# A change to a kernel

A Trainium2 kernel in raw Bass. Each change is traced through the code before it is run; then its result is given, and at the end why.

## The inputs

From the reference program:

~~~python
kernel_name = 'mk_adj_resnorm_d1_adj_r2_607cfe'
_drawn_inputs = setup_inputs
def setup_inputs(seed: int=0):
    np.random.seed(seed)
    _w = jnp.asarray
    def _rec_inputs():
        import jax
        import jax.numpy as jnp
        _gk = jax.random.key(seed)
        x = -0.0002928 + 1 * jax.random.normal(jax.random.fold_in(_gk, 1), (16, 512, 256), jnp.float32)
        _a = jax.random.bernoulli(jax.random.fold_in(_gk, 2), 0.0078125, (16, 512, 512))
        _a = jnp.logical_or(_a, jnp.eye(512, dtype=bool))
        adj = _a.astype(jnp.int32)
        return (x, adj)
    x, adj = _rec_inputs()
    def _L0_gnn_setup():
        import jax, jax.numpy as jnp
        import numpy as np
        B, N, D = (8, 512, 256)
        NH = 8
        DK = D // NH
        key = jax.random.key(seed)
        ks = jax.random.split(key, 6)
        x = jax.random.normal(ks[0], (B, N, D), dtype=jnp.float32)
        adj = jax.random.randint(ks[1], (B, N, N), 0, 2, dtype=jnp.int32)
        adj = jnp.maximum(adj, jnp.eye(N, dtype=jnp.int32)[None])
        s = 1.0 / np.sqrt(D)
        Wq = jax.random.normal(ks[2], (D, D), dtype=jnp.float32) * s
        Wk = jax.random.normal(ks[3], (D, D), dtype=jnp.float32) * s
        Wv = jax.random.normal(ks[4], (D, D), dtype=jnp.float32) * s
        Wo = jax.random.normal(ks[5], (D, D), dtype=jnp.float32) * s
        return {'x': x, 'adj': adj, 'Wq': Wq, 'Wk': Wk, 'Wv': Wv, 'Wo': Wo}
    _L0_gnn_all = _L0_gnn_setup()
    _L0_gnn_in = {k: v for k, v in _L0_gnn_all.items() if k in ('Wq', 'Wk', 'Wv', 'Wo')}
    del _L0_gnn_all
    return {'x': x, 'adj': adj, 'L0_gnn_Wq': _L0_gnn_in['Wq'], 'L0_gnn_Wk': _L0_gnn_in['Wk'], 'L0_gnn_Wv': _L0_gnn_in['Wv'], 'L0_gnn_Wo': _L0_gnn_in['Wo']}
def setup_inputs(seed=0):
    import zlib
    import numpy as np
    out = dict(_drawn_inputs(seed))
    spreads = {}
    factors = {}
    for name, (base, spread) in spreads.items():
        noise = np.random.default_rng([zlib.crc32(name.encode()), seed]).standard_normal(out[name].shape)
        drawn = base * np.exp(spread * noise) if base else spread * noise
        out[name] = jnp.asarray(drawn.astype(out[name].dtype))
    for name, factor in factors.items():
        out[name] = (out[name] * factor).astype(out[name].dtype)
    return out
~~~

## The kernel

This version passes the check below. Parts that the changes do not touch are left out, as marked.

~~~python
from contextlib import ExitStack
import concourse.bass as bass
from concourse import mybir
F32 = mybir.dt.float32
F32R = mybir.dt.float32r
BF16 = mybir.dt.bfloat16
I32 = mybir.dt.int32
ALU = mybir.AluOpType
ACT = mybir.ActivationFunctionType
B, N, D, H = 16, 512, 256, 8
DK = D // H
P = 128
NT = N // P
KT = D // P
HG = P // DK
G = H // HG
TILES = H * NT
ROWS = 3 * DK
# ... lines 19 to 22 left out
QUADS = TILES // HG
SLOTS = 4
SEEDED = (0, 1, 2, 3, 4, 5)
AHEAD = 2
ST_BANKS = 3
# ... lines 28 to 30 left out
LEAD = 8
class Batch:
    def __init__(self, off):
        self.off = off
    def plus(self, n):
        return Batch(self.off + n)
    @property
    def parity(self):
        return self.off % 2
    @property
    def exists(self):
        return 0 <= self.off < B
    def count(self, per_batch, k):
        return self.off * per_batch + k
# ... lines 45 to 47 left out
    def index(self):
# ... lines 49 to 60 left out
def wait(eng, sem, value):
    if value > 0:
        eng.wait_ge(sem, value)
def wait_apart(eng, sem, value, passed):
    if value > 0:
        eng.wait_ge(sem, value).then_inc(passed, 1)
# ... lines 67 to 77 left out
EXTRA = [(0, "den", 1, 0, -1), (0, "pv", 0, 0, 0), (1, "max_t", 1, 0, 0), (1, "x_t", 0, 0, 2), (3, "pv", 0, 1, 0),
         (4, "out", 0, 0, -1), (7, "out", 0, 1, -1), (8, "out", 1, 0, -1), (8, "out", 1, 1, -1), (8, "x_t", 1, 0, 2),
         (10, "pv", 0, 2, 0), (10, "pv", 0, 3, 0), (11, "qk", 0, 0, 2), (12, "qk", 0, 1, 2), (13, "qk", 1, 0, 2),
         (14, "qk", 1, 1, 2), (15, "pv", 1, 0, 0), (17, "den", 0, 0, 0), (17, "max_t", 0, 0, 1), (17, "pv", 1, 1, 0),
         (19, "v", 0, 0, 1), (20, "v", 0, 1, 1), (22, "v", 1, 0, 1), (23, "v", 1, 1, 1), (24, "pv", 1, 2, 0),
         (25, "qk", 2, 0, 2), (26, "pv", 1, 3, 0), (27, "qk", 2, 1, 2), (28, "qk", 3, 0, 2), (31, "qk", 3, 1, 2)]
EXTRA_FIRST = [(7, "x_t", 0, 0, 2), (8, "x_t", 1, 0, 2), (11, "qk", 0, 0, 2), (12, "qk", 0, 1, 2),
               (13, "qk", 1, 0, 2), (14, "qk", 1, 1, 2), (20, "qk", 2, 0, 2), (23, "qk", 2, 1, 2),
               (29, "qk", 3, 0, 2)]
EXTRA_SECOND = [(-1, "x_t", 0, 0, 2), (-1, "x_t", 1, 0, 2), (-1, "qk", 3, 1, 1), (-1, "v", 0, 0, 1),
                (-1, "v", 0, 1, 1), (-1, "v", 1, 0, 1), (-1, "v", 1, 1, 1), (11, "qk", 0, 0, 2), (12, "qk", 0, 1, 2),
                (13, "qk", 1, 0, 2), (14, "qk", 1, 1, 2), (16, "max_t", 0, 0, 1), (25, "qk", 2, 0, 2),
                (27, "qk", 2, 1, 2), (28, "qk", 3, 0, 2), (31, "qk", 3, 1, 2)]
# ... lines 91 to 98 stand in the diff
                (12, "qk", 0, 2), (15, "qk", 1, 2), (16, "rows", 0, -1), (17, "max_t", 0, 1), (20, "v", 0, 1),
                (22, "rows", 1, -1), (23, "rows", 2, -1), (24, "v", 1, 1), (27, "qk", 2, 2), (28, "rows", 3, -1),
                (31, "qk", 3, 2)]
SCALAR_EXTRA_FIRST = [(-1, "x_t", 0, 2), (11, "x_t", 1, 2), (12, "qk", 0, 2), (14, "qk", 1, 2), (25, "qk", 2, 2)]
SCALAR_EXTRA_SECOND = [(-1, "x_t", 0, 2), (-1, "x_t", 1, 2), (-1, "v", 0, 1), (-1, "v", 1, 1), (2, "qk", 3, 1),
                       (12, "qk", 0, 2), (14, "qk", 1, 2), (17, "max_t", 0, 1), (28, "qk", 2, 2), (31, "qk", 3, 2)]
SCALAR_EXTRA_LAST = [(-1, "evac", 1, -1), (1, "max_t", 1, 0), (12, "evac", 0, 0), (21, "rows", 0, -1),
                     (25, "rows", 1, -1), (28, "rows", 2, -1), (29, "rows", 3, -1)]
SCALAR_EXTRA_END = [(0, "evac", 1, -1), (9, "rows", 0, -1)]
# ... lines 108 to 114 stand in the diff
                (12, "mask", 1, 2), (13, "mean", 0, -1), (13, "qk", 0, 2), (15, "shift", 0, -1), (15, "qk", 1, 2),
                (17, "turn", 0, 0), (17, "invert", 0, 0), (18, "spread", 0, 0), (24, "mask", 2, 2),
                (25, "mask", 3, 2), (31, "qk", 2, 2), (31, "qk", 3, 2)]
VECTOR_EXTRA_FIRST = [(10, "x_t", 0, 2), (11, "x_t", 1, 2), (12, "mask", 0, 2), (12, "mask", 1, 2), (13, "qk", 0, 2),
                      (17, "mask", 2, 2), (19, "qk", 1, 2), (28, "mask", 3, 2)]
VECTOR_EXTRA_SECOND = [(-1, "x_t", 0, 2), (-1, "x_t", 1, 2), (3, "qk", 2, 1), (5, "qk", 3, 1), (12, "qk", 0, 2),
                       (12, "mask", 0, 2), (12, "mask", 1, 2), (15, "qk", 1, 2), (23, "mask", 2, 2),
                       (28, "mask", 3, 2), (31, "qk", 2, 2), (31, "qk", 3, 2)]
VECTOR_EXTRA_LAST = [(-1, "turn", 1, -1), (1, "invert", 1, -1), (1, "spread", 1, -1), (8, "out", 0, -1),
                     (8, "stats", 0, -1), (9, "out", 1, -1), (11, "stats", 1, -1), (16, "turn", 0, 0),
                     (16, "mean", 0, -1), (18, "shift", 0, -1), (20, "invert", 0, 0), (26, "spread", 0, 0),
                     (26, "attn", 0, 0)]
VECTOR_EXTRA_END = [(-1, "turn", 1, -1), (2, "invert", 1, -1), (7, "spread", 1, -1), (7, "attn", 1, -1),
# ... lines 128 to 130 left out
TABLES = {"EXTRA": (EXTRA_FIRST, EXTRA_SECOND, EXTRA, EXTRA_LAST, EXTRA_END),
          "SCALAR_EXTRA": (SCALAR_EXTRA_FIRST, SCALAR_EXTRA_SECOND, SCALAR_EXTRA, SCALAR_EXTRA_LAST, SCALAR_EXTRA_END),
          "GPSIMD_EXTRA": (GPSIMD_EXTRA_FIRST, GPSIMD_EXTRA_SECOND, GPSIMD_EXTRA, GPSIMD_EXTRA_LAST, GPSIMD_EXTRA_END),
          "VECTOR_EXTRA": (VECTOR_EXTRA_FIRST, VECTOR_EXTRA_SECOND, VECTOR_EXTRA, VECTOR_EXTRA_LAST, VECTOR_EXTRA_END),
          "SYNC_JOBS": (SYNC_JOBS_FIRST, SYNC_JOBS_SECOND, SYNC_JOBS, SYNC_JOBS_LAST, SYNC_JOBS_END)}
def graph_attention(nc, x, adj, wq, wk, wv, wo, out):
    with ExitStack() as ctx:
        def sb(name, shape, dt):
            return ctx.enter_context(nc.sbuf_tensor(name, shape, dt))
        def psum(name):
            return ctx.enter_context(nc.psum_tensor(name, [P, 512], F32))
        def sem(name):
            return ctx.enter_context(nc.semaphore(name))
        w_o = sb("w_o", [P, KT, D], F32)
        w_hi = {n: sb(f"w_hi_{n}", [P, KT, D], F32R) for n in "qkv"}
# ... lines 146 to 151 stand in the diff
        adj_in = sb("adj_in", [P, NT // 2, N], I32)
        y = sb("y", [P, NT, D], F32)
        mask = [sb(f"mask{p}", [P, NT, N], BF16) for p in range(2)]
        mask_t = [sb(f"mask_t{p}", [P, NT, N], BF16) for p in range(2)]
        x_hi = [sb(f"x_hi{p}", [P, KT, N], F32R) for p in range(2)]
        x_lo = [sb(f"x_lo{p}", [P, KT, N], F32R) for p in range(2)]
        hi = [sb(f"hi_{n}{g}", [P, N], F32R) for g in range(G) for n in "qk"]
        lo = [sb(f"lo_{n}{g}", [P, N], F32R) for g in range(G) for n in "qk"]
        q_pack = [sb(f"q_pack{p}", [P, H, N], F32R) for p in range(2)]
        k_pack = [sb(f"k_pack{p}", [P, H, N], F32R) for p in range(2)]
        v_sb = [sb(f"v_sb{p}", [P, NT, D], F32) for p in range(2)]
        row_max = [sb(f"row_max{p}", [P, G, HG, NT], F32) for p in range(2)]
        neg_max = [sb(f"neg_max{g}", [HG * NT, P], F32R) for g in range(G)]
        probs_t = sb("probs_t", [P, SLOTS, HG, N], F32)
        probs_sum = [sb(f"probs_sum{g}", [P, HG, N], F32) for g in range(G)]
        den_t = sb("den_t", [P, N], F32)
        inv_t = sb("inv_t", [P, N], F32)
        inv_den = sb("inv_den", [P, N // DK], F32)
        attn_t = [sb(f"attn_t{g}", [P, N], F32) for g in range(G)]
        stats = sb("stats", [P, NT, 6], F32)
        mean_var = sb("mean_var", [P, NT, 2], F32)
        var_eps = sb("var_eps", [P, NT], F32)
        rstd = sb("rstd", [P, NT], F32)
        shift = sb("shift", [P, NT], F32)
        ps_s = [psum(f"ps_s{i}") for i in range(2)]
        ps_st = [psum(f"ps_st{i}") for i in range(ST_BANKS)]
        ps_pv = psum("ps_pv")
        ps_short = [psum(f"ps_short{i}") for i in range(2)]
        w_loaded = {n: sem(f"w_{n}_loaded") for n in "qkvo"}
# ... lines 181 to 187 stand in the diff
        bits_set = sem("bits_set")
        x_t_ready = sem("x_t_ready")
        qk_ready = sem("qk_ready")
        max_t_ready = sem("max_t_ready")
        v_ready = sem("v_ready")
        out_ready = sem("out_ready")
        scores_ready = sem("scores_ready")
# ... lines 195 to 203 stand in the diff
        max_copied = sem("max_copied")
        v_copied = sem("v_copied")
        pv_copied = sem("pv_copied")
        probs_ready = sem("probs_ready")
        consts_made = sem("consts_made")
        mask_made = sem("mask_made")
        mask_turned = [sem(f"mask_turned{p}") for p in range(2)]
# ... lines 211 to 213 left out
        max_done = sem("max_done")
        den_turned = sem("den_turned")
        den_inverted = sem("den_inverted")
        inv_den_made = sem("inv_den_made")
        attn_ready = sem("attn_ready")
        residual_added = sem("residual_added")
        stats_made = sem("stats_made")
        mean_var_made = sem("mean_var_made")
        normed = sem("normed")
        dve_passed = sem("dve_passed")
        sp_passed = sem("sp_passed")
        zeroed = sem("zeroed")
        idents_made = sem("idents_made")
        ones_row_made = sem("ones_row_made")
        probs_summed = sem("probs_summed")
        var_eps_made = sem("var_eps_made")
        rstd_made = sem("rstd_made")
        shift_made = sem("shift_made")
        def seeds_before(n):
            return sum(i % (2 * NT) in SEEDED for i in range(n))
        def by_dve(b, n):
            return b.off == B - 1 and n >= LEAD + AHEAD
        def in_parts(b):
            return b.off == B - 1
        def slot_of(g, t):
            return (g * NT + t) % SLOTS
        def bank_before(n):
            return n - ST_BANKS if n >= ST_BANKS else (TILES - 1 - (TILES - 1 - n) % ST_BANKS) - TILES
        x_v = x.rearrange("b (t p) d -> b p t d", p=P)
        adj_v = adj.rearrange("b (t p) m -> b p t m", p=P)
        out_v = out.rearrange("b (t p) d -> b p t d", p=P)
        SHORT_READ = {"x_t": (x_lo_copied, 2), "qk": (lo_copied, 4), "max_t": (max_copied, 2),
                      "v": (v_copied, 2), "out": (residual_added, 2),
# ... lines 247 to 278 stand in the diff
                    job, part, rel = in_bank[-1]
                    s, per = SHORT_READ[job]
                    wait(eng, s, period.plus(rel).count(per, part + 1))
                    return
                period = period.plus(-1)
        block = ctx.enter_context(nc.Block())
        @block.sync
        def _(sp):
            def lay_out(b, g):
                wait_apart(sp, scores_t_ready, b.count(TILES, NT * HG * (g + 1) - 2 * TILES), sp_passed)
                for i, (pack, srcs) in enumerate(((q_pack, (hi[2 * g], lo[2 * g], hi[2 * g])),
                                                 (k_pack, (hi[2 * g + 1], hi[2 * g + 1], lo[2 * g + 1])))):
                    wait_apart(sp, lo_copied, b.count(4, 2 * g + i + 1), sp_passed)
                    for c, src in enumerate(srcs):
                        sp.dma_start(pack[b.parity][c:ROWS:3, g * HG:(g + 1) * HG, :].bitcast(F32),
                                     src[:, :].bitcast(F32)).then_inc(packs_laid[b.parity][g], 16)
            def lay_out_max(b, g):
                wait_apart(sp, max_copied, b.count(2, g + 1), sp_passed)
                sp.dma_start(q_pack[b.parity][ROWS:ROWS + 1, g * HG:(g + 1) * HG, :].bitcast(F32),
                             neg_max[g][:, :].bitcast(F32)).then_inc(max_laid[b.parity][g], 16)
            def load_x(b, half):
                if half == 0 or not among_first(b):
                    wait_apart(sp, x_t_ready, b.count(2, half), sp_passed)
                sp.dma_start(x_in_of(b, half), x_v[b.index, :, 2 * half:2 * half + 2, :]).then_inc(x_loaded[half], 16)
            def turn_mask(b, t):
                if t == 0:
                    wait_apart(sp, scores_t_ready, b.count(TILES, -TILES), sp_passed)
                wait_apart(sp, mask_made, b.count(NT, t + 1), sp_passed)
                sp.dma_start_transpose(mask_t[b.parity][:, :, t * P:(t + 1) * P], mask[b.parity][:, t, :]
                                       ).then_inc(mask_turned[b.parity], 16)
            def load_adj(b, half):
# ... lines 310 to 322 stand in the diff
                    "residual": load_residual, "store": store}
            def period(b):
                if b.off == FIRST + 1:
                    load_x(Batch(1), 0)
                    load_x(Batch(1), 1)
                for job, part, rel in timed("SYNC_JOBS", b):
                    if b.plus(rel).exists and not (job == "x" and among_first(b.plus(rel))):
                        jobs[job](b.plus(rel), part)
# ... lines 331 to 337 stand in the diff
            pe.wait_ge(consts_made, 1)
            for bank in ps_st:
                for t in range(NT):
                    mm = pe.matmul(bank[:, t * P:(t + 1) * P], ident_bf[:, :], ident_bf[:, :], start=(t == 0),
                                   stop=(t == NT - 1), skip_group_check=True)
            mm.then_inc(bits_set, 1)
            for _ in range(WARM_UP):
                pe.matmul(ps_pv[:, 0:P], ident_bf[:, :], ident_bf[:, :], start=True, stop=True)
            def scores(b, n):
                g, t, i = place(n)
                if n % (NT * HG) == 0:
                    wait(pe, packs_laid[b.parity][g], b.count_of_parity(PACKS, PACKS))
                wait(pe, max_done, b.count(TILES, n - 1))
                pe.matmul(ps_s[n % 2][:, :], q_pack[b.parity][0:ROWS, g * HG + i, t * P:(t + 1) * P],
                          k_pack[b.parity][0:ROWS, g * HG + i, :], start=True, stop=True).then_inc(scores_ready, 1)
            def scores_transposed(b, n):
                g, t, i = place(n)
                if n % (NT * HG) == 0:
                    wait(pe, max_laid[b.parity][g], b.count_of_parity(16, 16))
                    if b.off < 2:
                        pe.wait_ge(ones_row_made, b.off + 1)
                bank, seeded = ps_st[n % ST_BANKS], seeds_before(n + 1) > seeds_before(n)
                if seeded and by_dve(b, n):
                    pe.wait_ge(late_seeded, seeds_before(n + 1) - seeds_before(LEAD + AHEAD))
                elif seeded:
                    pe.wait_ge(mask_seeded, b.count(seeds_before(TILES), seeds_before(n + 1)))
                else:
                    wait(pe, probs_ready, b.count(TILES, bank_before(n) + 1))
                    if n < 2 * HG:
                        pe.wait_ge(mask_turned[b.parity], b.count_of_parity(16 * NT, 16 * NT))
                mm = pe.matmul(bank[:, :], k_pack[b.parity][0:ROWS + 1, g * HG + i, t * P:(t + 1) * P],
                               q_pack[b.parity][0:ROWS + 1, g * HG + i, :], start=not seeded, stop=seeded,
                               skip_group_check=True)
                if not seeded:
                    mm = pe.matmul(bank[:, :], ident_bf[:, :], mask_t[b.parity][:, t, :], start=False, stop=True,
                                   skip_group_check=True)
                mm.then_inc(scores_t_ready, 1)
            def probs_times_v(b, g, t):
                wait(pe, probs_ready, b.count(TILES, HG * (g * NT + t + 1)))
# ... lines 377 to 399 stand in the diff
                    mm = pe.matmul(bank[i * DK:(i + 1) * DK, :], ones[:, :], probs_sum[g][:, i, :],
                                   start=True, stop=True)
                mm.then_inc(den_ready, 1)
            def x_transposed(b, u, _, bank):
                pe.wait_ge(x_loaded[u], b.count(16, 16))
                for k in range(KT):
                    for i in range(2):
                        at = (2 * k + i) * P
                        mm = pe.transpose(bank[:, at:at + P], x_in_of(b, u)[:, i, k * P:(k + 1) * P], ident[:, :])
                mm.then_inc(x_t_ready, 1)
            def project_qk(b, u, k, bank):
                wait(pe, x_lo_copied, b.count(2, 2))
                if b.off == 0 and u < 2:
                    pe.wait_ge(w_lo_made, u + 1)
                n, cols = "qk"[u % 2], slice(u // 2 * P, (u // 2 + 1) * P)
                for i, (w, xt) in enumerate(((w_hi, x_hi), (w_hi, x_lo), (w_lo, x_hi))):
                    mm = pe.matmul(bank[:, :], w[n][:, k, cols], xt[b.parity][:, k, :],
                                   start=(k == 0 and i == 0), stop=(k == KT - 1 and i == 2))
                if k == KT - 1:
                    mm.then_inc(qk_ready, 1)
            def project_v(b, u, i, bank):
                wait(pe, x_lo_copied, b.count(2, 2))
                if b.off == 0:
                    pe.wait_ge(w_lo_made, 3)
                at = slice((2 * u + i) * P, (2 * u + i + 1) * P)
                for k in range(KT):
                    for p, (xt, w) in enumerate(((x_hi, w_hi), (x_hi, w_lo), (x_lo, w_hi))):
                        mm = pe.matmul(bank[:, i * D:(i + 1) * D], xt[b.parity][:, k, at], w["v"][:, k, :],
                                       start=(k == 0 and p == 0), stop=(k == KT - 1 and p == 2))
                if i == 1:
                    mm.then_inc(v_ready, 1)
            def max_transposed(b, g, _, bank):
                wait(pe, max_done, b.count(TILES, NT * HG * (g + 1)))
                pe.transpose(bank[0:HG * NT, 0:P], row_max[b.parity][:, g, :, :].rearrange("p h t -> p (h t)"),
                             ident[:, :]).then_inc(max_t_ready, 1)
# ... lines 435 to 448 stand in the diff
                for g in range(1 if in_parts(b) else 0, G):
                    mm = pe.matmul(bank[:, i * D:(i + 1) * D], attn_t[g][:, t * P:(t + 1) * P], w_o[:, g, :],
                                   start=(g == 0), stop=(g == G - 1), skip_group_check=in_parts(b))
# ... lines 452 to 458 stand in the diff
                    if batch.exists and pos >= 0:
                        scores_transposed(batch, n)
                    if b.plus(1).exists and pos >= 0:
                        scores(b.plus(1), pos)
                        if b.off == -1 and pos < KEEP_BUSY:
                            for cols in (N // 2, N):
                                mm = pe.matmul(ps_st[ST_BANKS - 1][:, 0:cols], w_hi["q"][:, 0, 0:P],
                                               x_hi[0][:, 0, 0:cols], start=True, stop=True)
                            if pos == KEEP_BUSY - 1:
                                mm.then_inc(bits_set, 1)
                    for after, job, part, piece, rel in timed("EXTRA", b):
                        batch = b.plus(rel)
                        if after != pos or not batch.exists:
                            continue
# ... lines 473 to 481 stand in the diff
            for i, (n, w) in enumerate(zip("qkvo", (wq, wk, wv, wo))):
                w_to = probs_t[:, 0, i, :].rearrange("p (k n) -> p k n", k=KT) if n in "qkv" else w_o[:, :, :]
                act.dma_start(w_to, w.rearrange("(k p) n -> p k n", p=P)).then_inc(w_loaded[n], 16)
            def split_weights(i):
                act.wait_ge(w_loaded["qkv"[i]], 16)
                act.copy(w_hi["qkv"[i]][:, :, :], probs_t[:, 0, i, :].rearrange("p (k n) -> p k n", k=KT)
                         ).then_inc(w_hi_made, 1)
            split_weights(0)
            split_weights(1)
            def probs(b, n):
# ... lines 492 to 499 stand in the diff
            def seed(b, n):
                if seeds_before(n + 1) > seeds_before(n) and not by_dve(b, n):
                    if n == 0:
                        act.wait_ge(bits_set, 1)
                        act.wait_ge(mask_turned[b.parity], b.count_of_parity(16 * NT, 16 * NT))
                    if b.off == 0 and n == ST_BANKS - 1:
                        act.wait_ge(bits_set, 2)
                    wait(act, probs_ready, b.count(TILES, bank_before(n) + 1))
                    act.copy(ps_st[n % ST_BANKS][:, :], mask_t[b.parity][:, place(n)[1], :]).then_inc(mask_seeded, 1)
            def copy_x_hi(b, u, bank):
                wait(act, qk_ready, b.count(4, -4))
                wait(act, v_ready, b.count(2, -2))
                act.wait_ge(x_t_ready, b.count(2, u + 1))
                act.copy(x_hi[b.parity][:, :, 2 * u * P:2 * (u + 1) * P],
                         bank[:, :].rearrange("p (k n) -> p k n", k=KT)).then_inc(x_hi_copied, 1)
            def copy_hi(b, u, bank):
                if b.plus(-1).exists:
                    act.wait_ge(packs_laid[b.plus(-1).parity][u // 2], b.plus(-1).count_of_parity(PACKS, PACKS))
                act.wait_ge(qk_ready, b.count(4, u + 1))
                act.copy(hi[u][:, :], bank[:, :]).then_inc(hi_copied, 1)
            def copy_v(b, u, bank):
                wait(act, pv_ready, b.count(QUADS, -QUADS))
                act.wait_ge(v_ready, b.count(2, u + 1))
                act.copy(v_sb[b.parity][:, 2 * u:2 * u + 2, :],
                         bank[:, :].rearrange("p (t d) -> p t d", t=2)).then_inc(v_copied, 1)
            def copy_max(b, g, bank):
                act.wait_ge(max_t_ready, b.count(2, g + 1))
# ... lines 527 to 536 stand in the diff
                if in_parts(b) and t > 0:
# ... lines 538 to 550 stand in the diff
                        probs(batch, n)
                    batch, n = tile_at(b, pos + LEAD + AHEAD)
                    if batch.exists and pos >= 0:
                        seed(batch, n)
                    for after, job, part, rel in timed("SCALAR_EXTRA", b):
                        if after == pos and b.plus(rel).exists:
                            bank = None if job in ("evac", "rows") else bank_of(job, part, b.plus(rel))
                            jobs[job](b.plus(rel), part, bank)
            run_periods(act, period)
        @block.vector
        def _(dve):
            dve.memset(minus_half[:, :], -0.5)
            dve.memset(ones[:, :], 1.0).then_inc(consts_made, 1)
# ... lines 564 to 569 left out
            def maximum(b, n):
                g, t, i = place(n)
                if n == 0:
                    wait(dve, max_t_ready, b.count(2, -2))
                if g == 0 and i == 0:
                    dve.wait_ge(mask_made, b.count(NT, t + 1))
                wait_apart(dve, scores_ready, b.count(TILES, n + 1), dve_passed)
                dve.tensor_tensor_reduce(ps_s[n % 2][:, :], ps_s[n % 2][:, :], mask[b.parity][:, t, :], 1.0, -3.0e38,
                                         ALU.add, ALU.max, row_max[b.parity][:, g, i, t:t + 1]
                                         ).then_inc(max_done, 1)
            def copy_x_lo(b, u):
# ... lines 581 to 583 left out
                dve.tensor_tensor(x_lo[b.parity][:, :, half], x_t,
                                  x_hi[b.parity][:, :, half].bitcast(F32), ALU.subtract).then_inc(x_lo_copied, 1)
            def copy_lo(b, u):
                bank = bank_of("qk", u, b)
                dve.wait_ge(hi_copied, b.count(4, u + 1))
                dve.tensor_tensor(lo[u][:, :], bank[:, :], hi[u][:, :].bitcast(F32),
                                  ALU.subtract).then_inc(lo_copied, 1)
            def make_mask(b, t):
                if t == 0:
                    wait(dve, mask_turned[b.parity], b.count_of_parity(16 * NT, 0))
                if t % 2 == 0:
                    dve.wait_ge(adj_loaded, b.count(32, 8 * t + 16))
                dve.tensor_scalar(mask[b.parity][:, t, :], adj_in[:, t % 2, :], 0, MASKED,
                                  ALU.is_equal, ALU.mult).then_inc(mask_made, 1)
            def seed(b, n):
                if by_dve(b, n) and seeds_before(n + 1) > seeds_before(n):
# ... lines 600 to 609 stand in the diff
                dve.reciprocal(inv_den[:, :], den_t[:, 0:N:DK]).then_inc(den_inverted, 1)
# ... lines 611 to 634 stand in the diff
                for t in range(NT):
                    ins = dve.bn_aggr(mean_var[:, t, :], stats[:, t, :])
                ins.then_inc(mean_var_made, 1)
                dve.wait_ge(mean_var_made, b.count(1, 1))
                dve.tensor_scalar(var_eps[:, :], mean_var[:, :, 1], EPS, None, ALU.add).then_inc(var_eps_made, 1)
            def make_shift(b, _):
                dve.wait_ge(rstd_made, b.count(1, 1))
                dve.scalar_tensor_tensor(out=shift[:, :], in0=mean_var[:, :, 0], scalar=-1.0, in1=rstd[:, :],
# ... lines 643 to 651 stand in the diff
            def period(b):
                if b.off == -1:
                    split_weights(2)
                for pos in range(-1, TILES):
                    if b.plus(1).exists and pos >= 0:
                        maximum(b.plus(1), pos)
                    batch, n = tile_at(b, pos + LEAD + AHEAD)
                    if batch.exists and pos >= 0:
                        seed(batch, n)
                    for after, job, part, rel in timed("VECTOR_EXTRA", b):
                        if after == pos and b.plus(rel).exists:
                            jobs[job](b.plus(rel), part)
            run_periods(dve, period)
        @block.gpsimd
        def _(pool):
            for n, idt in enumerate((ident, ident_bf)):
                pool.memset(idt[:, :], 0.0).then_inc(zeroed, 1)
                pool.wait_ge(zeroed, n + 1)
                pool.affine_select(out=idt[:, :], in_=idt[:, :], compare_op=ALU.not_equal, fill=1.0, base=0,
                                   pattern=[[-1, P]], channel_multiplier=1).then_inc(idents_made, 1)
            for p in range(2):
                pool.wait_ge(idents_made if p == 0 else ones_row_made, 2 - p)
# ... lines 674 to 676 left out
            def sum_probs(b, g, t):
                if t == 1:
                    wait(pool, den_ready, b.count(2, g - 1))
                pool.wait_ge(probs_ready, b.count(TILES, HG * (g * NT + t + 1)))
                if t == 1:
                    so_far = probs_t[:, slot_of(g, 0), :, :]
                else:
                    so_far = probs_sum[g][:, :, :]
                    pool.wait_ge(probs_summed, b.count(2 * (NT - 1), (NT - 1) * g + t - 1))
                for i in range(HG):
                    ins = pool.tensor_tensor(probs_sum[g][:, i, :], so_far[:, i, :], probs_t[:, slot_of(g, t), i, :],
                                             ALU.add)
                ins.then_inc(probs_summed, 1)
            def reciprocal_std(b, _):
                pool.wait_ge(var_eps_made, b.count(1, 1))
                pool.tensor_tensor(rstd[:, :], var_eps[:, :], minus_half[:, :], ALU.pow).then_inc(rstd_made, 1)
            def normalise(b, g):
                if in_parts(b):
                    return
                pool.wait_ge(pv_copied, b.count(2, g + 1))
                pool.wait_ge(inv_den_made, b.count(2, g + 1))
                pool.tensor_tensor(attn_t[g][:, :], attn_t[g][:, :], inv_t[:, :], ALU.mult).then_inc(attn_ready, 1)
            jobs = {"rstd": reciprocal_std, "attn": normalise}
            def period(b):
# ... lines 701 to 707 stand in the diff
                            jobs[job](b.plus(rel), part)
            run_periods(pool, period)
def kernel(x, adj, L0_gnn_Wq, L0_gnn_Wk, L0_gnn_Wv, L0_gnn_Wo):
    import numpy as np
    import concourse.bacc as bacc
    from concourse.bass_utils import run_bass_kernel_spmd
    nc = bacc.Bacc("TRN2", target_bir_lowering=False, num_devices=1)
    arrays = {"in_x": x, "in_adj": adj, "in_wq": L0_gnn_Wq, "in_wk": L0_gnn_Wk, "in_wv": L0_gnn_Wv, "in_wo": L0_gnn_Wo}
    for name in ("in_wq", "in_wk"):
        arrays[name] = np.asarray(arrays[name]).reshape(D, G, HG, DK).transpose(0, 1, 3, 2).reshape(D, D)
# ... lines 718 to 724 left out
~~~

## The check

Each version is built for the chip and then run in the instruction-level simulator with its race detector on. The run must end, and the outputs must be finite and agree with the reference within bounds. A version can fail by a data race, a semaphore race, a deadlock, NaN or inf, wrong values, a read of memory that it has not written, or a refusal by the build. The simulator fills memory that was never written with NaN and refuses most reads of bytes that still belong to an earlier tile.

## Change 1, to the kernel above

~~~diff
--- before.py
+++ after.py
@@ -91,8 +91,8 @@
 EXTRA_LAST = [(-1, "den", 1, 0, -1), (-1, "max_t", 1, 0, 0), (1, "pv", 0, 0, 0), (2, "pv", 0, 1, 0),
               (4, "out", 0, 0, -1), (7, "out", 0, 1, -1), (8, "out", 1, 0, -1), (9, "pv", 0, 2, 0),
               (10, "out", 1, 1, -1), (11, "pv", 0, 3, 0), (15, "pv", 1, 0, 0), (17, "den", 0, 0, 0),
-              (18, "pv", 1, 1, 0), (23, "pv", 1, 2, 0), (23, "pv", 1, 3, 0), (24, "out_first", 0, 0, 0),
-              (24, "out_first", 1, 0, 0), (30, "den", 1, 0, 0)]
+              (18, "pv", 1, 1, 0), (23, "pv", 1, 2, 0), (23, "out_first", 0, 0, 0), (23, "out_first", 1, 0, 0),
+              (23, "pv", 1, 3, 0), (23, "add_x", 0, 0, 0), (23, "add_x", 1, 0, 0), (30, "den", 1, 0, 0)]
 EXTRA_END = [(2, "out", 0, 0, -1), (12, "out", 0, 1, -1), (19, "out", 1, 0, -1), (26, "out", 1, 1, -1)]
 SHORT = [(job, part, rel) for _, job, part, piece, rel in EXTRA if job != "pv" and piece == 0]
 SCALAR_EXTRA = [(-1, "evac", 1, -1), (1, "max_t", 1, 0), (1, "x_t", 0, 2), (9, "x_t", 1, 2), (11, "evac", 0, 0),
@@ -108,7 +108,7 @@
 GPSIMD_EXTRA = [(-1, "attn", 1, -1), (9, "rstd", 0, -1), (23, "attn", 0, 0)]
 GPSIMD_EXTRA_FIRST = []
 GPSIMD_EXTRA_SECOND = []
-GPSIMD_EXTRA_LAST = [(9, "attn", 1, -1), (12, "rstd", 0, -1)]
+GPSIMD_EXTRA_LAST = [(-1, "attn", 1, -1), (12, "rstd", 0, -1)]
 GPSIMD_EXTRA_END = [(19, "rstd", 0, -1)]
 VECTOR_EXTRA = [(-1, "turn", 1, -1), (1, "invert", 1, -1), (1, "spread", 1, -1), (2, "x_t", 0, 2), (6, "out", 0, -1),
                 (8, "stats", 0, -1), (9, "out", 1, -1), (9, "x_t", 1, 2), (10, "stats", 1, -1), (12, "mask", 0, 2),
@@ -146,6 +146,7 @@
         w_lo = {n: sb(f"w_lo_{n}", [P, KT, D], F32R) for n in "qkv"}
         ident = sb("ident", [P, P], F32)
         ident_bf = sb("ident_bf", [P, P], BF16)
+        ident_r = sb("ident_r", [P, P], F32R)
         ones = sb("ones", [P, DK], F32)
         minus_half = sb("minus_half", [P, NT], F32)
         x_in = sb("x_in", [P, NT // 2, D], F32)
@@ -181,7 +182,7 @@
         x_loaded = [sem(f"x_loaded{i}") for i in range(2)]
         adj_loaded = sem("adj_loaded")
         residual_loaded = sem("residual_loaded")
-        last_residual_loaded = sem("last_residual_loaded")
+        last_normed = [sem(f"last_normed{u}") for u in range(2)]
         packs_laid = [[sem(f"packs_laid{p}{g}") for g in range(G)] for p in range(2)]
         max_laid = [[sem(f"max_laid{p}{g}") for g in range(G)] for p in range(2)]
         out_stored = sem("out_stored")
@@ -195,9 +196,9 @@
         scores_t_ready = sem("scores_t_ready")
         den_ready = sem("den_ready")
         pv_ready = sem("pv_ready")
-        last_pv_ready = sem("last_pv_ready")
         mask_seeded = sem("mask_seeded")
         late_seeded = sem("late_seeded")
+        ident_r_made = sem("ident_r_made")
         w_hi_made = sem("w_hi_made")
         x_hi_copied = sem("x_hi_copied")
         hi_copied = sem("hi_copied")
@@ -247,32 +248,36 @@
                       "den": (den_turned, 2)}
         def among_first(b):
             return b.off < 2
+        def sums_of(b, t):
+            if in_parts(b):
+                return bank_of("out", t // 2, b)[:, t % 2 * D:(t % 2 + 1) * D]
+            return y[:, t, :]
         def y_of(b):
             if b.off < B - 1:
                 return y[:, :, :]
             return adj_in[:, :, :].bitcast(F32).rearrange("p a (t d) -> p (a t) d", d=D)
         def x_in_of(b, half):
             return y[:, 2 - 2 * b.off:4 - 2 * b.off, :] if half == 1 and among_first(b) else x_in[:, :, :]
-        def sums_alone(b):
-            return b.off == B - 1
+        def sums_alone(b, g):
+            return b.off == B - 1 and g == G - 1
         def bank_number(job, part):
             return [(j, p) for j, p, _ in SHORT].index((job, part)) % 2
-        def own_bank(job, b):
-            return job == "qk" and b.off == 0 or job == "den" and sums_alone(b)
+        def own_bank(job, part, b):
+            return job == "qk" and b.off == 0 or job == "den" and sums_alone(b, part)
         def bank_of(job, part, b):
-            if job == "den" and own_bank(job, b):
+            if job == "den" and own_bank(job, part, b):
                 return ps_s[part]
-            if own_bank(job, b):
+            if own_bank(job, part, b):
                 return (ps_s[0], ps_s[1], ps_pv, ps_st[0])[part]
             return ps_short[bank_number(job, part)]
         def wait_short_bank(eng, b, job, part, rel):
-            if own_bank(job, b.plus(rel)):
+            if own_bank(job, part, b.plus(rel)):
                 return
             period, bank = b, bank_number(job, part)
             while period.off > FIRST:
                 in_bank = [(j, p, r) for _, j, p, piece, r in timed("EXTRA", period)
                            if (j, p, r) in SHORT and piece == 0 and bank_number(j, p) == bank
-                           and period.plus(r).exists and not own_bank(j, period.plus(r))]
+                           and period.plus(r).exists and not own_bank(j, p, period.plus(r))]
                 if period is b:
                     in_bank = in_bank[:in_bank.index((job, part, rel))]
                 if in_bank:
@@ -310,13 +315,17 @@
                 wait_apart(sp, mask_made, b.count(NT, 2 * half), sp_passed)
                 sp.dma_start(adj_in[:, :, :], adj_v[b.index, :, 2 * half:2 * half + 2, :]).then_inc(adj_loaded, 16)
             def load_residual(b, _):
-                if b.off < B - 1:
-                    wait_apart(sp, out_stored, b.count(16, 0), sp_passed)
-                else:
-                    wait_apart(sp, mask_made, b.count(NT, NT), sp_passed)
-                sp.dma_start(y_of(b), x_v[b.index]).then_inc(
-                    residual_loaded if b.off < B - 1 else last_residual_loaded, 16)
+                if in_parts(b):
+                    return
+                wait_apart(sp, out_stored, b.count(16, 0), sp_passed)
+                sp.dma_start(y[:, :, :], x_v[b.index]).then_inc(residual_loaded, 16)
             def store(b, _):
+                if in_parts(b):
+                    for u in (1, 0):
+                        wait_apart(sp, last_normed[u], 2, sp_passed)
+                        sp.dma_start(out_v[b.index, :, 2 * u:2 * u + 2, :], y_of(b)[:, 2 * u:2 * u + 2, :]
+                                     ).then_inc(out_stored, 16)
+                    return
                 wait_apart(sp, normed, b.count(NT, NT), sp_passed)
                 sp.dma_start(out_v[b.index], y_of(b)).then_inc(out_stored, 16)
             jobs = {"x": load_x, "adj": load_adj, "turn": turn_mask, "pack": lay_out, "max": lay_out_max,
@@ -331,7 +340,7 @@
             load_x(Batch(0), 0)
             load_x(Batch(0), 1)
             run_periods(sp, period)
-            sp.wait_ge(out_stored, 16 * B)
+            sp.wait_ge(out_stored, 16 * (B + 1))
         @block.tensor
         def _(pe):
             pe.wait_ge(idents_made, 2)
@@ -377,23 +386,21 @@
                 if t == 0:
                     wait(pe, v_copied, b.count(2, 2))
                     wait(pe, pv_copied, b.count(2, g))
+                if sums_alone(b, g):
+                    if t == 0:
+                        pe.wait_ge(max_done, b.count(TILES, TILES))
+                    for i in range(HG):
+                        mm = pe.matmul(bank_of("den", g, b)[i * DK:(i + 1) * DK, :], ones[:, :],
+                                       probs_t[:, slot_of(g, t), i, :], start=(t == 0), stop=(t == NT - 1))
+                    if t == NT - 1:
+                        mm.then_inc(den_ready, 1)
                 for i in range(HG):
                     h = g * HG + i
                     mm = pe.matmul(ps_pv[i * DK:(i + 1) * DK, :], v_sb[b.parity][:, t, h * DK:(h + 1) * DK],
                                    probs_t[:, slot_of(g, t), i, :], start=(t == 0), stop=(t == NT - 1))
-                if not sums_alone(b):
-                    mm.then_inc(pv_ready, 1)
-                    return
-                if t == 0:
-                    pe.wait_ge(max_done, b.count(TILES, TILES))
-                if t == NT - 1:
-                    mm.then_inc(last_pv_ready, 1)
-                for i in range(HG):
-                    mm = pe.matmul(bank_of("den", g, b)[i * DK:(i + 1) * DK, :], ones[:, :],
-                                   probs_t[:, slot_of(g, t), i, :], start=(t == 0), stop=(t == NT - 1))
                 mm.then_inc(pv_ready, 1)
             def denominators(b, g, _, bank):
-                if sums_alone(b):
+                if sums_alone(b, g):
                     return
                 wait(pe, probs_summed, b.count(2 * (NT - 1), (NT - 1) * (g + 1)))
                 for i in range(HG):
@@ -435,14 +442,25 @@
             def project_out_first(b, u, _, bank):
                 wait(pe, attn_ready, b.count(2, 1))
                 wait(pe, residual_added, b.count(2, 0))
-                wait(pe, den_turned, b.count(2, 0))
+                wait(pe, den_turned, b.count(2, 1))
+                wait(pe, v_copied, b.count(2, 2))
                 wait(pe, max_copied, b.count(2, 2))
                 for i in range(2):
                     t = 2 * u + i
                     pe.matmul(bank[:, i * D:(i + 1) * D], attn_t[0][:, t * P:(t + 1) * P], w_o[:, 0, :],
                               start=(i == 0), stop=False, skip_group_check=True)
+            def add_x(b, u, _, bank):
+                if u == 0:
+                    pe.wait_ge(ident_r_made, 1)
+                for i in range(2):
+                    t = 2 * u + i
+                    for k in range(KT):
+                        for part in (x_hi, x_lo):
+                            pe.matmul(bank[:, i * D + k * P:i * D + (k + 1) * P],
+                                      part[b.parity][:, k, t * P:(t + 1) * P], ident_r[:, :], start=False, stop=False,
+                                      skip_group_check=True)
             def project_out(b, u, i, bank):
-                wait(pe, attn_ready, b.count(2, 2))
+                wait(pe, attn_ready, b.count(2, 2 + (u if in_parts(b) else 0)))
                 if b.off == 0:
                     pe.wait_ge(w_loaded["o"], 16)
                 t = 2 * u + i
@@ -452,7 +470,7 @@
                 if i == 1:
                     mm.then_inc(out_ready, 1)
             jobs = {"x_t": x_transposed, "qk": project_qk, "v": project_v, "max_t": max_transposed,
-                    "out": project_out, "out_first": project_out_first, "den": denominators}
+                    "out": project_out, "out_first": project_out_first, "add_x": add_x, "den": denominators}
             def period(b):
                 for pos in range(-1, TILES):
                     batch, n = tile_at(b, pos + LEAD)
@@ -473,9 +491,9 @@
                         if job == "pv":
                             probs_times_v(batch, part, piece)
                             continue
-                        if piece == 0 and job != "out_first" and not (job == "out" and in_parts(batch)):
+                        if piece == 0 and job not in ("out_first", "add_x") and not (job == "out" and in_parts(batch)):
                             wait_short_bank(pe, b, job, part, rel)
-                        jobs[job](batch, part, piece, bank_of("out" if job == "out_first" else job, part, batch))
+                        jobs[job](batch, part, piece, bank_of("out" if job in ("out_first", "add_x") else job, part, batch))
             run_periods(pe, period)
         @block.scalar
         def _(act):
@@ -492,8 +510,7 @@
                 g, t, i = place(n)
                 if i == 0:
                     wait(act, pv_ready, b.count(QUADS, n // HG - SLOTS + 1))
-                    if not (sums_alone(b) and g == G - 1):
-                        wait(act, probs_summed, b.count(2 * (NT - 1), (NT - 1) * (g - 1) + max(1, t)))
+                    wait(act, probs_summed, b.count(2 * (NT - 1), (NT - 1) * (g - 1) + max(1, t)))
                 act.wait_ge(scores_t_ready, b.count(TILES, n + 1))
                 act.activation(probs_t[:, slot_of(g, t), i, :], ps_st[n % ST_BANKS][:, :], ACT.Exp,
                                scale=SCALE).then_inc(probs_ready, 1)
@@ -527,10 +544,7 @@
                 wait(act, max_laid[b.plus(-1).parity][g], b.plus(-1).count_of_parity(16, 16) if b.off else 0)
                 act.mul(neg_max[g][:, :], bank[0:HG * NT, 0:P], -1.0).then_inc(max_copied, 1)
             def copy_pv(b, g, _):
-                if sums_alone(b):
-                    act.wait_ge(last_pv_ready, g + 1)
-                else:
-                    act.wait_ge(pv_ready, b.count(QUADS, NT * (g + 1)))
+                act.wait_ge(pv_ready, b.count(QUADS, NT * (g + 1)))
                 wait(act, out_ready, b.count(2, 0))
                 act.activation(attn_t[g][:, :], ps_pv[:, :], ACT.Relu).then_inc(pv_copied, 1)
             def normalise_rows(b, t, _):
@@ -538,13 +552,16 @@
                     return
                 if t == 0:
                     act.wait_ge(shift_made, b.count(1, 1))
-                act.activation(y_of(b)[:, t, :], y_of(b)[:, t, :], ACT.Identity, bias=shift[:, t:t + 1],
-                               scale=rstd[:, t:t + 1]).then_inc(normed, 1)
+                act.activation(y_of(b)[:, t, :], sums_of(b, t), ACT.Identity, bias=shift[:, t:t + 1],
+                               scale=rstd[:, t:t + 1]).then_inc(last_normed[0] if in_parts(b) else normed, 1)
             jobs = {"x_t": copy_x_hi, "qk": copy_hi, "v": copy_v, "max_t": copy_max,
                     "evac": copy_pv, "rows": normalise_rows}
             def period(b):
                 if b.off == -1:
                     split_weights(2)
+                if in_parts(b):
+                    act.wait_ge(idents_made, 1)
+                    act.copy(ident_r[:, :], ident[:, :]).then_inc(ident_r_made, 1)
                 for pos in range(-1, TILES):
                     batch, n = tile_at(b, pos + LEAD)
                     if batch.exists and pos >= 0:
@@ -600,10 +617,7 @@
                     dve.wait_ge(probs_ready, b.count(TILES, bank_before(n) + 1))
                     dve.tensor_copy(ps_st[n % ST_BANKS][:, :], mask_t[b.parity][:, place(n)[1], :]).then_inc(late_seeded, 1)
             def turn(b, g):
-                if sums_alone(b):
-                    dve.wait_ge(pv_ready, b.count(QUADS, NT * (g + 1)))
-                else:
-                    dve.wait_ge(den_ready, b.count(2, g + 1))
+                dve.wait_ge(den_ready, b.count(2, g + 1))
                 dve.transpose(den_t[:, :], bank_of("den", g, b)[:, :]).then_inc(den_turned, 1)
             def invert(b, g):
                 dve.wait_ge(den_turned, b.count(2, g + 1))
@@ -611,24 +625,35 @@
             def spread(b, g):
                 wait(dve, attn_ready, b.count(2, g))
                 dve.wait_ge(den_inverted, b.count(2, g + 1))
-                each = inv_den[:, :].rearrange("p (c o) -> p c o", o=1).broadcast_to([P, N // DK, DK])
-                dve.transpose(inv_t[:, :].rearrange("p (c r) -> p c r", r=DK), each).then_inc(inv_den_made, 1)
+                if sums_alone(b, g):
+                    spread_columns(0, N // 2)
+                    normalise_columns(b, g, 0, N // 2)
+                    spread_columns(N // 2, N)
+                    return
+                spread_columns(0, N)
+            def spread_columns(a, z):
+                each = inv_den[:, a // DK:z // DK].rearrange("p (c o) -> p c o", o=1).broadcast_to([P, (z - a) // DK, DK])
+                dve.transpose(inv_t[:, a:z].rearrange("p (c r) -> p c r", r=DK), each).then_inc(inv_den_made, 1)
+            def normalise_columns(b, g, a, z):
+                dve.wait_ge(pv_copied, b.count(2, g + 1))
+                dve.wait_ge(inv_den_made, b.count(2, g + 1) + (1 if a else 0))
+                dve.tensor_tensor(attn_t[g][:, a:z], attn_t[g][:, a:z], inv_t[:, a:z], ALU.mult).then_inc(attn_ready, 1)
             def normalise(b, g):
-                dve.wait_ge(pv_copied, b.count(2, g + 1))
-                dve.wait_ge(inv_den_made, b.count(2, g + 1))
-                dve.tensor_tensor(attn_t[g][:, :], attn_t[g][:, :], inv_t[:, :], ALU.mult).then_inc(attn_ready, 1)
+                normalise_columns(b, g, N // 2 if sums_alone(b, g) else 0, N)
             def add_residual(b, u):
-                if b.off < B - 1:
-                    dve.wait_ge(residual_loaded, b.count(16, 16))
-                else:
-                    dve.wait_ge(last_residual_loaded, 16)
+                if in_parts(b):
+                    return
+                dve.wait_ge(residual_loaded, b.count(16, 16))
                 dve.wait_ge(out_ready, b.count(2, u + 1))
                 rows = y_of(b)[:, 2 * u:2 * u + 2, :].rearrange("p t d -> p (t d)")
                 dve.tensor_tensor(rows, bank_of("out", u, b)[:, :], rows, ALU.add).then_inc(residual_added, 1)
             def statistics(b, u):
-                dve.wait_ge(residual_added, b.count(2, u + 1))
+                if in_parts(b):
+                    dve.wait_ge(out_ready, b.count(2, u + 1))
+                else:
+                    dve.wait_ge(residual_added, b.count(2, u + 1))
                 for t in (2 * u, 2 * u + 1):
-                    dve.bn_stats(stats[:, t, :], y_of(b)[:, t, :]).then_inc(stats_made, 1)
+                    dve.bn_stats(stats[:, t, :], sums_of(b, t)).then_inc(stats_made, 1)
             def mean_and_variance(b, _):
                 wait(dve, normed, b.count(NT, 0))
                 wait_apart(dve, stats_made, b.count(NT, NT), dve_passed)
@@ -643,9 +668,12 @@
                                          op0=ALU.mult, op1=ALU.mult).then_inc(shift_made, 1)
             def normalise_row(b, t):
                 if in_parts(b):
+                    t = (0, 2, 3, 1)[t]
                     dve.wait_ge(shift_made, b.count(1, 1))
-                    dve.tensor_scalar(y_of(b)[:, t, :], y_of(b)[:, t, :], rstd[:, t:t + 1], shift[:, t:t + 1],
-                                      ALU.mult, ALU.add).then_inc(normed, 1)
+                    if t == 1:
+                        dve.wait_ge(last_normed[0], 1)
+                    dve.tensor_scalar(y_of(b)[:, t, :], sums_of(b, t), rstd[:, t:t + 1], shift[:, t:t + 1],
+                                      ALU.mult, ALU.add).then_inc(last_normed[t // 2], 1)
             jobs = {"mask": make_mask, "attn": normalise, "rows": normalise_row, "turn": turn, "invert": invert, "spread": spread, "x_t": copy_x_lo,
                     "qk": copy_lo, "out": add_residual, "stats": statistics, "mean": mean_and_variance,
                     "shift": make_shift}
@@ -701,7 +729,7 @@
                 for pos in range(-1, TILES):
                     batch, n = tile_at(b, pos + LEAD)
                     g, t, i = place(n)
-                    if batch.exists and i == HG - 1 and t > 0 and pos >= 0 and not sums_alone(batch):
+                    if batch.exists and i == HG - 1 and t > 0 and pos >= 0 and not sums_alone(batch, g):
                         sum_probs(batch, g, t)
                     for after, job, part, rel in timed("GPSIMD_EXTRA", b):
                         if after == pos and b.plus(rel).exists:
~~~

### Trace

1. Hunks in order.
- EXTRA_LAST: `out_first` moves to pos 23 between pv(1,2) and pv(1,3); two `add_x` jobs are added.
- GPSIMD_EXTRA_LAST: attn(14,1) moves from pos 9 to -1.
- `ident_r` is added. Semaphores: `last_normed[0..1]` and `ident_r_made` come in, `last_residual_loaded` and `last_pv_ready` go.
- `sums_of` is new; `sums_alone` and `own_bank` take the group or part.
- `load_residual` is empty for batch 15; `store` becomes two DMAs; the final wait is 16*(B+1).
- `probs_times_v`: denominator matmuls come before pv, for group 1 only; `denominators` runs for group 0.
- `out_first` waits, `add_x`, and the `project_out` wait change.
- ScalarE: probs wait, copy_pv wait, row 0 source, `ident_r` copy.
- VectorE: turn, spread in halves, statistics and rows taken from PSUM.
- GpSimd: sums for (15,0).

2. Space. Bytes per partition: weights 14336; ident, ident_bf, ident_r, ones, minus_half 1424; x_in, adj_in, y 10240; masks 16384; x_hi/x_lo 16384; hi/lo 16384; packs 65536; v_sb 8192; row_max and neg_max 1280; probs_t 32768; probs_sum 16384; den_t, inv_t, inv_den 4160; attn_t 4096; small ones 176. The total is 207744. The Trainium skill's SBUF page gives about 208 KiB usable, so about 5,100 bytes remain. One semaphore net is added.

3. Banks. SHORT in order: den1, max_t1, x_t0, out0, out1, x_t1, qk0, qk1, den0, ... So out0 is on ps_short[1], and out1 and den0 are on ps_short[0]. den(15,0) now lands in ps_short[0]. Is that bank free at pos 17? `wait_short_bank` finds out(14,1) as the last user in the period and waits residual_added 30, which is its reader. It is free. For (30, "den", 1), (den,1,0) is not in SHORT, so `.index` would raise; `own_bank` is true for part 1 and returns first.

4. out_first(u=1) overwrites ps_short[0]. Does the read of den(15,0) come first? `wait(pe, den_turned, b.count(2, 1))` is 31, which turn(15,0) makes. For ps_short[1], max_t(15,1) is covered by max_copied 32, and out(14) by residual_added 30. Closed.

5. Group 1 denominators in ps_s[1]: at t=0, `max_done` 512 covers the last VectorE use. Each i writes its own 32-partition quadrant with start at t=0, so no bit clear crosses groups. `den_ready` rises on the t=3 matmul, and pv_ready on the later pv matmul. The TensorE page says matmuls complete in program order, so pv_ready also covers the denominator reads of a slot. den_ready: (15,0) gives 31 at pos 17, group 1 gives 32 at pos 23. turn waits 31, then 32.

6. Slot reuse. sum_probs(15,0,t) is issued for n=7 (period 14, pos 31), n=11 (pos 3) and n=15 (pos 7), giving probs_summed 91, 92, 93. probs for n=16, 20, 24, 28 waits 91, 91, 92, 93: each is the sum that read the slot being overwritten (t=1 also reads slot 0). probs_sum[0] is rewritten after den_ready 29, which is den(14,0). Closed.

7. Does pool deadlock? attn(14,1) at pos -1 waits pv_copied 30 (ScalarE pos -1) and inv_den_made 30 (VectorE pos 1). VectorE before that seeds n=10 (probs tile 7) and n=11 (tile 8). probs(8) waits probs_summed 89, which comes from period 14. So pool proceeds to 92 and 93. Pool rstd at pos 12 waits on mean at VectorE pos 16, which follows turn(15,0), which needs den at PE pos 17, which needs probs_summed 93 from pool pos 7, before rstd. PE pos 17 runs tile 25, seeded by VectorE at pos 15. No cycle.

8. PE at pos 23 stops for attn_ready 31, made by VectorE at pos 26. Does VectorE or ScalarE need pv(1,3) before then? VectorE needs probs for its seeds, rstd(14) and den_turned 31. probs(28) waits pv_ready 120+4, from pv(0,3). Neither needs pv(1,3). copy_pv(15,1) waits 128 only in the final period. No cycle.

9. add_x arithmetic. lhsT is x_hi[:, k, t*P..] with d on partitions, rhs is the identity, and the output is [token, d in chunk k] at columns i*D+k*P: that is x. x_hi plus x_lo restores the value closely. Both operands are F32R. Buffers of parity 1 have no later writer, since batch 17 does not exist, and PE waited x_lo_copied for batch 15 in earlier jobs. `ident_r` is written by ScalarE at the start of period 15 after idents_made 1, which the `ident` select raises first; PE waits ident_r_made.

10. Accumulation bits. out_first i=0 clears the bank's bits and writes columns 0-255; i=1 without start finds clear bits and overwrites 256-511. add_x adds where bits are set. The final g=1 matmul has start=False. pv(1,3), between them, uses ps_pv and ps_s[1], so it clears nothing here.

11. Halves. spread(15,1): columns 0-255 take inv_den_made to 32, multiply takes attn_ready to 32; columns 256-511 take inv_den_made to 33, then attn waits 33 and raises attn_ready to 33. `2 + u` makes out u=0 wait 32 (t=0,1: columns 0-255) and u=1 wait 33 (t=2,3). inv_den columns 0-7 and 8-15 match. Each VectorE read after write has its semaphore: pv_copied, inv_den_made and den_inverted. attn_ready has pool and VectorE incrementers, but spread(15,0) waits 30 before VectorE adds its own.

12. Statistics. bn_stats for u=0 waits out_ready 31 and reads ps_short[1], while PE may write ps_short[0]: different banks. u=1 waits 32.

13. Rows. Could ScalarE and VectorE meet in a bank? ScalarE does t=0 from ps_short[1]. VectorE's jobs map 1,2,3 to t=2,3,1: t=2,3 are in ps_short[0], and t=1 waits last_normed[0] ≥ 1, which only ScalarE can have supplied. The VECTOR_EXTRA_END row entries are left out; the old count of NT in `normed` with ScalarE supplying one implies three VectorE rows, and part 0 is ScalarE's. last_normed ends at 2 and 2.

14. Destination adj_in: the old load waited mask_made; that wait is gone. Does ScalarE write row 0 before the last mask read? It waits shift_made for batch 15, raised by VectorE after its mask instructions, and VectorE had waited adj_loaded. Ordered. The 4x256 fp32 view fits the 4096 bytes.

15. Store. Each half waits its own count of 2. Increments: 15*16 + 2*16 = 272 = 16*17, the final wait. `normed` stops at 60, and mean(15) waits 60. load_residual stops at batch 14, where add_residual expects 240 = 15*16. No printed line waits for more.

16. Weighing: no step left a fault. The riskiest new access is the ScalarE row 0 read of ps_short[1] beside VectorE's rows, closed by `dve.wait_ge(last_normed[0], 1)` and the order (0, 2, 3, 1). Next is out_first over den(15,0), closed by den_turned 31. The forecast is a pass; the residual risk lies in left-out table rows.

Verdict before the run: it passes the check (chance of passing: 88 in 100).

### Result

The version passed the check.

## Why change 1 passed

A near version failed with a data race:

~~~text
PsumBankConflict: PSUM bank conflict (core 0): Activation READ(ps_short1) and the earlier DVE READ(ps_short1) both use PSUM bank 7, partitions 0-31, and nothing orders them: the earlier instruction is DVE instruction #1496 and engine Activation is only synchronized with DVE instructions through #1495.
[cut]
~~~

From that version to this one:

~~~diff
--- before.py
+++ after.py
@@ -322,5 +322,5 @@
             def store(b, _):
                 if in_parts(b):
-                    for u in range(2):
+                    for u in (1, 0):
                         wait_apart(sp, last_normed[u], 2, sp_passed)
                         sp.dma_start(out_v[b.index, :, 2 * u:2 * u + 2, :], y_of(b)[:, 2 * u:2 * u + 2, :]
@@ -669,5 +669,8 @@
             def normalise_row(b, t):
                 if in_parts(b):
+                    t = (0, 2, 3, 1)[t]
                     dve.wait_ge(shift_made, b.count(1, 1))
+                    if t == 1:
+                        dve.wait_ge(last_normed[0], 1)
                     dve.tensor_scalar(y_of(b)[:, t, :], sums_of(b, t), rstd[:, t:t + 1], shift[:, t:t + 1],
                                       ALU.mult, ALU.add).then_inc(last_normed[t // 2], 1)
~~~

In the last batch, `sums_of` makes the row normalisation read its sums from PSUM. Rows 0 and 1 share the "out" part 0 bank, `ps_short[1]`, and rows 2 and 3 share `ps_short[0]`. ScalarE takes row 0 and VectorE the others, and both engines start once `shift_made` is up. The easiest break is therefore two engines reading one bank at once.

The near version lacked `t = (0, 2, 3, 1)[t]` and the wait before row 1. Its message names an Activation read and an earlier DVE read of `ps_short1`, bank 7, with Activation synchronized only through DVE #1495. The pair is likely ScalarE's row 0 read and VectorE's row 1 read (#1496), since `shift_made` can order ScalarE only behind the shift and earlier instructions.

Now `dve.wait_ge(last_normed[0], 1)` orders row 1 after row 0. Of the two increments of `last_normed[0]`, VectorE's own comes after that wait, so only ScalarE's row 0 can meet it. The new order alone would synchronize nothing. It lets VectorE do rows 2 and 3 in the other bank first.

The rule comes from the message: both accesses are reads, yet they conflict. The Trainium skill's PSUM page agrees: ScalarE and VectorE reads of one bank and quadrant collide on trn2, even at disjoint columns.

The trace in hindsight. The forecast was right. Step 13 decided it: it placed row 0 and row 1 in `ps_short[1]`, rows 2 and 3 in `ps_short[0]`, and closed the pair with the wait on `last_normed[0]`, whose final counts recount to 2 and 2. Step 13 inferred VectorE's three rows from the old `normed` count, because the row entries of `VECTOR_EXTRA_END` are left out. The pass is consistent with that inference. It also settles for the simulator the doubts about deadlock (steps 7 and 8), the `out_first` overwrite (step 4) and the split `attn_ready` counts 32 and 33 (step 11). The chip was not run.

To carry over. When a change moves the source of work shared by ScalarE and VectorE from SBUF to PSUM, map each row to its bank and look for a semaphore between the two engines' accesses to one bank and quadrant, even if both only read.
